# A change to a kernel

A Trainium2 kernel in raw Bass. Each change is traced through the code before it is run; then its result is given, and at the end why.

## The inputs

From the reference program:

~~~python
kernel_name = 'mk_metaformer_d4_conv_nchw256_r4_7f69bf'
~~~

The reference program's inputs, by name, type and shape:

~~~text
x: float32 [16, 64, 16, 16]
L0_conv_memory: float32 [1, 64, 1, 16]
L0_conv_W_qkv: float32 [384, 64]
L0_conv_W_out: float32 [64, 128]
L0_conv_b_out: float32 [64]
L0_conv_ln_g: float32 [64]
L0_conv_ln_b: float32 [64]
L0_ffn_router_w: float32 [8, 64]
L0_ffn_w1: float32 [8, 682, 64]
L0_ffn_w2: float32 [8, 64, 682]
L0_ffn_w3: float32 [8, 682, 64]
L1_conv_q1_w: float32 [32, 32]
L1_conv_q1_b: float32 [32]
L1_conv_q2_w: float32 [32, 32]
L1_conv_q2_b: float32 [32]
L1_conv_k1_w: float32 [32, 32]
L1_conv_k1_b: float32 [32]
L1_conv_k2_w: float32 [32, 32]
L1_conv_k2_b: float32 [32]
L1_conv_v1_w: float32 [32, 32]
L1_conv_v1_b: float32 [32]
L1_conv_v2_w: float32 [32, 32]
L1_conv_v2_b: float32 [32]
L1_conv_proj1_w: float32 [32, 32]
L1_conv_proj1_b: float32 [32]
L1_conv_proj2_w: float32 [32, 32]
L1_conv_proj2_b: float32 [32]
L1_conv_logit_scale: float32 [8, 1, 1]
L1_conv_mlp_w1: float32 [32, 2]
L1_conv_mlp_b1: float32 [32]
L1_conv_mlp_w2: float32 [8, 32]
L1_ffn_gate_w: float32 [64, 8]
L1_ffn_gate_b: float32 [8]
L1_ffn_W1: float32 [8, 64, 128]
L1_ffn_b1: float32 [8, 128]
L1_ffn_W2: float32 [8, 128, 64]
L1_ffn_b2: float32 [8, 64]
L2_conv_W: float32 [64, 64]
L2_conv_bias: float32 [64]
L2_ffn_Wg: float32 [64, 8]
L2_ffn_bg: float32 [8]
L2_ffn_W1: float32 [8, 64, 256]
L2_ffn_b1: float32 [8, 256]
L2_ffn_W2: float32 [8, 256, 64]
L2_ffn_b2: float32 [8, 64]
L3_conv_W: float32 [64, 64, 3, 3]
L3_ffn_router_w: float32 [8, 64]
L3_ffn_w1: float32 [8, 64, 64]
L3_ffn_b1: float32 [8, 64]
L3_ffn_w2: float32 [8, 64, 64]
L3_ffn_b2: float32 [8, 64]
~~~

## The kernel

This version passes the check below. Parts that the changes do not touch are left out, as marked.

~~~python
from contextlib import ExitStack
import numpy as np
import concourse.bass as bass
from concourse import mybir
F32 = mybir.dt.float32
F16 = mybir.dt.float16
BF16 = mybir.dt.bfloat16
ALU = mybir.AluOpType
ACT = mybir.ActivationFunctionType
AX = mybir.AxisListType
P = 128
C = 64
# ... lines 13 to 18 left out
TPG = 4
GROUPS = NT // TPG
# ... lines 21 to 39 left out
TOKEN_SCALE, WEIGHT_SCALE = 1024.0, 64.0
UNSCALE = 1.0 / (TOKEN_SCALE * WEIGHT_SCALE)
# ... lines 42 to 59 left out
        at = self.base + self.k - self.start * self.per
# ... lines 61 to 63 left out
def metaformer(nc, x, ident, wt_rank, selector_d, sort_d, rows_d, slots_d, L0, F0, L1, F1, L2, F2, L3, F3, out):
    ctx = ExitStack()
    with ctx:
# ... lines 67 to 74 left out
        idn = sb("idn", [P, P])
# ... lines 76 to 153 left out
        def norm_stage(eps, stacked=False, prepare=None, beside=None):
# ... lines 155 to 160 left out
            def wide(v, s):
                return v.unsqueeze(2).broadcast_to((P, s.stop - s.start, C))
            with nc.Block() as block:
                if n0 == 0:
                    @block.sync
                    def _(sp):
# ... lines 167 to 169 left out
                        load(sp, "const", idn[:, :], ident)
# ... lines 171 to 177 left out
                        load(sp, "f", ln_rows[:, :, :], L0[4].unsqueeze(0).broadcast_to((P, 3, C)))
# ... lines 179 to 225 left out
                def _(act):
# ... lines 227 to 243 left out
                    if stacked:
                        for k in range(GROUPS):
                            act.wait_ge(s_turned, GROUPS * n0 + k + 1)
                            nc.scalar.activation(x16[0:C, k * GTOK:(k + 1) * GTOK], ps[0:C, k, :], ACT.Copy,
                                                 scale=TOKEN_SCALE).then_inc(s_high, 1)
                        if n0 == 0:
                            nc.scalar.copy(idn_bf[:, :], idn[:, :])
                            nc.scalar.copy(idn16[:, :], idn[:, :])
# ... lines 252 to 272 left out
                def _(pe):
# ... lines 274 to 285 left out
                    for k in range(GROUPS):
                        if k % (GROUPS // 2) == 0:
                            pe.wait_ge(s_scaled, 2 * n0 + k // (GROUPS // 2) + 1)
                        for t in range(TPG):
                            last = nc.tensor.transpose(ps[0:C, k, t * P:(t + 1) * P],
                                                       xn_tok[:, k * TPG + t, :], idn[:, :])
# ... lines 292 to 300 left out
        class GroupNorm:
# ... lines 302 to 309 left out
            def wide(self, row, g):
                return st[:, row, self.tiles(g)].unsqueeze(2).broadcast_to((P, TPG, C))
# ... lines 312 to 340 left out
            def scale(self, dve, g):
# ... lines 342 to 349 left out
            def turn(self, pe, g):
# ... lines 351 to 354 left out
                for t in range(TPG):
                    last = nc.tensor.transpose(ps[0:C, self.bank, t * P:(t + 1) * P], xn_group[:, t, :], idn[:, :])
# ... lines 357 to 359 left out
            def copy(self, act, g):
                act.wait_ge(g_turned, g + (self.n0 + 1))
                if self.stacked:
                    nc.scalar.activation(x16[0:C, self.columns(g)], ps[0:C, self.bank, :], ACT.Copy,
                                         scale=TOKEN_SCALE).then_inc(g_high, 1)
# ... lines 365 to 370 left out
        class GroupNormInPlace(GroupNorm):
# ... lines 372 to 388 left out
            def scale(self, dve, g):
# ... lines 390 to 394 left out
            def turn(self, pe, g):
# ... lines 396 to 399 left out
                for t in range(TPG):
                    last = nc.tensor.transpose(self.turned(g)[:, t * P:(t + 1) * P], xn_tok[:, g * TPG + t, :], idn[:, :])
                last.then_inc(g_turned, 1)
            def copy(self, act, g):
                act.wait_ge(g_turned, g + (self.n0 + 1))
                nc.scalar.activation(x16[0:C, self.columns(g)], self.turned(g), ACT.Copy,
                                     scale=TOKEN_SCALE).then_inc(g_high, 1)
# ... lines 407 to 411 left out
        class SortNorm:
            def __init__(self, n0):
                self.base = 2 * n0
            def wide(self, row, q):
                return st[:, row, quarters[q]].unsqueeze(2).broadcast_to((P, NT // 4, C))
# ... lines 417 to 435 left out
            def scale(self, dve, q):
# ... lines 437 to 439 left out
        def linear_attention():
# ... lines 441 to 476 left out
            with nc.Block() as block:
                @block.scalar
                def _(act):
                    c = act_chain.on(act)
                    act.wait_ge(loaded["f"], want["f"])
                    nc.scalar.activation(qvk16[:, 0, :], qvk_w[:, :], ACT.Copy, scale=WEIGHT_SCALE).then_inc(l0_setup, 1)
# ... lines 483 to 488 left out
                    def exps(g):
                        act.wait_ge(k_max, g + 1)
                        for b in range(2):
                            nc.scalar.activation(k_exp[:, b, 0:N], kp[:, b, :], ACT.Exp, scale=UNSCALE,
# ... lines 493 to 497 left out
                        nc.scalar.activation(q_tok[:, :, :, :], q_tok[:, :, :, :], ACT.Exp,
                                             scale=UNSCALE).then_inc(q_exped, 1)
                    def take_values(g):
                        act.wait_ge(values_ps, g + 1)
                        nc.scalar.activation(v_tok[:, :, :], v_ps, ACT.Copy, scale=UNSCALE).then_inc(v_copied, 1)
# ... lines 503 to 528 left out
                def _(pe):
# ... lines 530 to 548 left out
                    def turn_keys(g):
                        pe.wait_ge(k_exped, g + 1)
                        for b in range(2):
                            for j in range(2):
                                nc.tensor.transpose(ps[:, 3, (2 * b + j) * P:(2 * b + j + 1) * P],
                                                    k_exp[:, b, j * P:(j + 1) * P], idn[:, :])
                            last = nc.tensor.transpose(ps[0:MEM, 4, b * P:(b + 1) * P],
                                                       k_exp[:, b, N:], idn[:, :])
                        last.then_inc(kt_ps, 1)
                    def turn_queries(g):
                        pe.wait_ge(q_ready, g + 1)
                        for t in range(TPG):
                            last = nc.tensor.transpose(ps[:, 7, t * P:(t + 1) * P],
                                                       q_tok[:, t, :, :].rearrange("p h d -> p (h d)"), idn[:, :])
# ... lines 563 to 610 left out
                def _(pool):
                    c = pool_chain.on(pool)
                    pool.wait_ge(loaded["f"], want["f"])
                    def rows(r):
                        return ln_rows[:, r, :].unsqueeze(1).broadcast_to((P, TPG, C))
                    def finish(g):
# ... lines 617 to 628 left out
                        nc.gpsimd.tensor_tensor(y_fin[:, :, :], y_tok[:, 0, :, :],
                                                y_st[:, 3, :].unsqueeze(2).broadcast_to((P, TPG, C)),
# ... lines 631 to 638 left out
                def _(dve):
# ... lines 640 to 646 left out
                    def wide4(v, n=C):
                        return v.unsqueeze(2).broadcast_to((P, TPG, n))
                    def rows(r):
                        return ln_rows[:, r, :].unsqueeze(1).broadcast_to((P, TPG, C))
# ... lines 651 to 663 left out
                    def maxima(g):
# ... lines 665 to 673 left out
                        nc.vector.tensor_tensor(q_tok[:, :, :, :], q_ps,
                                                q_st[:, 0, :, :].unsqueeze(3).broadcast_to((P, TPG, HEADS0, DH0)),
# ... lines 676 to 679 left out
                    def query_ready(g):
                        c.link(nc.vector.reciprocal(q_st[:, 1, :, :], q_st[:, 0, :, :]))
                        nc.vector.tensor_tensor(q_tok[:, :, :, :], q_tok[:, :, :, :],
                                                q_st[:, 1, :, :].unsqueeze(3).broadcast_to((P, TPG, HEADS0, DH0)),
# ... lines 684 to 688 left out
                    def masked(g):
                        dve.wait_ge(ctx_ps, g + 1)
                        nc.vector.tensor_tensor(ctx_t[:, :, :],
                                                ps[:, 5, 0:2 * P].rearrange("p (b d) -> p b d", b=2),
                                                head_mask[:, :].unsqueeze(1).broadcast_to((P, 2, HID0)),
# ... lines 694 to 737 left out
                    sort_norm.scale(dve, 0)
# ... lines 739 to 744 left out
        at = dict.fromkeys(("phase", "tiles", "acts", "ys", "turns", "gated", "added", "chunks", "small"), 0)
# ... lines 746 to 754 left out
        def split_weights(chunks, engines, only=None):
# ... lines 756 to 766 left out
            if act is not None:
                for n, (src, col) in enumerate(chunks):
# ... lines 769 to 773 left out
                    nc.scalar.activation(w16[:, 0, col:col + width], w_stage[:, m % 4 * STAGE:m % 4 * STAGE + width],
                                         ACT.Copy, scale=WEIGHT_SCALE).then_inc(w_high, 1)
# ... lines 776 to 794 left out
        def route(dve, c, bank, gating):
# ... lines 796 to 799 left out
            def wide(v):
                return v.unsqueeze(2).broadcast_to((P, NT, E))
            ranks = rank[:, :].unsqueeze(1).broadcast_to((P, NT, E))
            c.link(nc.vector.tensor_scalar(logits, ps[:, bank, 0:NT * E].rearrange(
                "p (t e) -> p t e", e=E), UNSCALE, None, ALU.mult))
            c.link(nc.vector.tensor_tensor(logits, logits, router_b[:, :].unsqueeze(1).broadcast_to((P, NT, E)),
# ... lines 806 to 837 left out
        def half_wide(v):
            return v.unsqueeze(2).broadcast_to((P, NT // 2, E))
        half_ranks = rank[:, :].unsqueeze(1).broadcast_to((P, NT // 2, E))
# ... lines 841 to 850 left out
        def half_logits(dve, c, h, bank):
# ... lines 852 to 854 left out
            c.link(nc.vector.scalar_tensor_tensor(logits, at_ps, UNSCALE,
                                                  router_b[:, :].unsqueeze(1).broadcast_to((P, NT // 2, E)),
# ... lines 857 to 903 left out
        def late_experts(tiles_per_expert, func, gating, F, norm):
# ... lines 905 to 956 left out
            with nc.Block() as block:
# ... lines 958 to 963 left out
                def _(pe):
# ... lines 965 to 993 left out
                    def turn(p, pair, g):
                        pe.wait_ge(y_copied, pair + y0)
                        for t in range(TPG):
                            last = nc.tensor.transpose(ps[:, y_bank(p, pair), t * P:(t + 1) * P],
                                                       y_sb[:, p % 2, t * P:(t + 1) * P], idn[:, :])
# ... lines 999 to 1012 left out
                def _(act):
                    act.wait_ge(exp_in, p0 + 1)
                    nc.scalar.activation(rt[:, 1, :, :], rt[:, 1, :, :], ACT.Exp).then_inc(exp_done, 1)
                    def hidden(n, count, g):
                        act.wait_ge(h_ps, count + v0)
                        b = expert_tile[n]
                        nc.scalar.activation(hid[:, n % RING, :], ps[:, n % BATCH, :], func,
                                             bias=b1_col[:, b:b + 1], scale=UNSCALE).then_inc(h_act, 1)
# ... lines 1021 to 1039 left out
                def _(dve):
                    c = dve_chain.on(dve)
                    route(dve, c, LOGITS, gating)
                    def add(p, pair, g):
                        tiles = bass.ds(g * TPG, TPG)
                        dve.wait_ge(yt_ps, pair + t0)
                        nc.vector.tensor_tensor(
                            gated[:, :, :, :], ps[:, y_bank(p, pair), :].rearrange("p (t a c) -> p t a c", t=TPG, a=2),
                            gates[:, tiles, 2 * p:2 * p + 2].unsqueeze(3).broadcast_to((P, TPG, 2, C)),
# ... lines 1049 to 1054 left out
                    def step(i, s):
# ... lines 1056 to 1060 left out
                        if (g := group_of(s, i, N_AT + 1)) is not None:
                            norm.scale(dve, g)
# ... lines 1063 to 1067 left out
        def experts(tiles, func, F):
# ... lines 1069 to 1112 left out
            with nc.Block() as block:
                @block.tensor
                def _(pe):
# ... lines 1116 to 1158 left out
                    def step(i, k):
# ... lines 1160 to 1164 left out
                        if (g := group_of(k, i, Y_TURN)) is not None:
# ... lines 1166 to 1168 left out
                            for t in range(TPG):
                                last = nc.tensor.transpose(ps[:, YT, t * P:(t + 1) * P],
                                                           y_sb[:, t * P:(t + 1) * P], idn[:, :])
# ... lines 1172 to 1181 left out
                def _(act):
# ... lines 1183 to 1185 left out
                    def step(i, k):
                        if (tile := tile_of(k, i, 0)) is not None:
                            j, count, g = tile
                            act.wait_ge(h_ps, count + v0)
                            nc.scalar.activation(act_h[:, j % 4, :], ps[:, j % H_BANKS, :], func,
                                                 bias=b1_col[:, j:j + 1], scale=UNSCALE).then_inc(h_act, 1)
# ... lines 1192 to 1244 left out
        def cast_small(act, dve, biases):
            n = at["cast"]
            if act is not None:
                act.wait_ge(loaded["f"], want["f"])
                nc.scalar.activation(router16[:, 0, :], router_w[:, :], ACT.Copy, scale=WEIGHT_SCALE).then_inc(s_cast, 1)
# ... lines 1250 to 1274 left out
        def routed_experts():
# ... lines 1276 to 1287 left out
            def split_high(act, n):
                act.wait_ge(w_loaded[n % 2], 32 * (n // 2 + 1))
                nc.scalar.activation(w16[:, 0, n * CHUNK0:(n + 1) * CHUNK0],
                                     w_stage[:, n % 2 * CHUNK0:(n % 2 + 1) * CHUNK0], ACT.Copy,
                                     scale=WEIGHT_SCALE).then_inc(w_high_e, 1)
# ... lines 1293 to 1362 left out
            with nc.Block() as block:
# ... lines 1364 to 1381 left out
                def _(act):
# ... lines 1383 to 1391 left out
                    nc.scalar.copy(iota16[:, :, :], iota.unsqueeze(2).broadcast_to((P, P, 2)))
                    nc.scalar.activation(turn16[:, :], iota[:, 0:TOPK * NT], ACT.Copy, bias=1.0).then_inc(s_prepared, 1)
# ... lines 1394 to 1403 left out
                    for n in range(LIST_CHUNKS):
                        act.wait_ge(s_hot, n + 1)
                        nc.scalar.activation(coded[:, n % 2, :, 0, :, :], hot_col[:, n % 2, :, :, :], ACT.Copy,
                                             scale=pcol).then_inc(coded_row, 1)
                    for n in range(CHUNKS_FIRST, CHUNKS_BEFORE):
                        split_high(act, n)
                    def silu(b, q, n):
# ... lines 1411 to 1413 left out
                        nc.scalar.activation(act_h[:, n, :], ps[:, H1 + (q + n) % 2, :], ACT.Silu,
                                             scale=UNSCALE).then_inc(h_act, 1)
# ... lines 1416 to 1439 left out
                    for h, s in enumerate(halves):
                        act.wait_ge(y_loaded[h], 32)
                        for t in range(s.start, s.stop):
                            last = nc.scalar.activation(sq[:, t, :], sq[:, t, :], ACT.Copy, scale=gates[:, 1, t:t + 1])
# ... lines 1444 to 1480 left out
                def _(dve):
                    c = dve_chain.on(dve)
                    def wide(v, n):
                        return v.unsqueeze(2).broadcast_to((P, NT // 2, n))
                    def wide_all(v):
                        return v.unsqueeze(2).broadcast_to((P, NT, E))
# ... lines 1487 to 1494 left out
                    sort_norm.scale(dve, 1)
                    sort_norm.scale(dve, 2)
                    low(1)
                    low(2)
                    sort_norm.scale(dve, 3)
# ... lines 1500 to 1508 left out
                    ranks = rank[:, :].unsqueeze(1).broadcast_to((P, NT, E))
# ... lines 1510 to 1535 left out
                    c.link(nc.vector.tensor_tensor(more[:, :, :],
                                                   ps[:, PREFIX, E:2 * E].unsqueeze(2).broadcast_to((P, E, NT // 2)),
                                                   steps.unsqueeze(1).broadcast_to((P, E, NT // 2)), ALU.is_gt))
                    c.link(nc.vector.tensor_reduce(own, more[:, :, :], AX.X, ALU.add))
                    c.link(nc.vector.tensor_tensor(earlier[:, :, :], lower, own.unsqueeze(1).broadcast_to((P, E, E)), ALU.mult))
# ... lines 1541 to 1543 left out
                    c.link(nc.vector.tensor_tensor(rest, ranked, base.unsqueeze(1).broadcast_to((P, NT, E)), ALU.add))
# ... lines 1545 to 1557 left out
                    def of_chunk(v, n, rows):
                        return v[:, n * PER_CHUNK:(n + 1) * PER_CHUNK].rearrange(
                            "p (m n) -> p m n", n=2).unsqueeze(2).broadcast_to((P, PAIRS, rows, 2))
                    def every_pair(rows):
                        return iota16[:, 0:rows, :].unsqueeze(1).broadcast_to((P, PAIRS, rows, 2))
# ... lines 1563 to 1582 left out
                    c.link(nc.vector.tensor_tensor(ends[:, :, :], iota[0:1, 0:NB].unsqueeze(2).broadcast_to((1, NB, E - 1)),
                                                   last_[0:1, 0:E - 1].unsqueeze(1).broadcast_to((1, NB, E - 1)), ALU.is_ge))
# ... lines 1585 to 1598 left out
                    c.link(nc.vector.tensor_tensor(gates[:, :, :], gates[:, :, :],
                                                   inv.unsqueeze(1).broadcast_to((P, TOPK, NT)), ALU.mult))
# ... lines 1601 to 1768 left out
        def attention():
            qkv_w = sbl("qkv_w", [KC, 3 * C])
            proj_w = sbl("proj_w", [KC, C])
            scale = sbl("scale", [P, 2 * HEADS1])
# ... lines 1773 to 1804 left out
            scale_h = scale[:, 0:HEADS1]
            class Beside:
                def sync(self, sp):
                    load(sp, "l1", qkv_w[:, :], L1["qkv_w"])
                    load(sp, "l1", proj_w[:, :], L1["proj_w"])
                    load(sp, "l1", scale[:, :], L1["scale"].unsqueeze(0).broadcast_to((P, 2 * HEADS1)))
                    load_small(sp, F1)
                def vector(self, dve):
# ... lines 1813 to 1815 left out
                    for n in range(3):
                        w = qkv_w[0:C, n * C:(n + 1) * C]
                        nc.vector.tensor_tensor(w, w, idn[0:C, 0:C], ALU.add)
# ... lines 1819 to 1842 left out
            with nc.Block() as block:
# ... lines 1844 to 1918 left out
                def _(dve):
# ... lines 1920 to 1929 left out
                    def invert(p):
# ... lines 1931 to 1937 left out
                        c.link(nc.vector.tensor_tensor(
                            y, y, scale[:, :].unsqueeze(1).broadcast_to((P, 2 * TPG, 2 * HEADS1)), ALU.mult))
                    def split_parts(g):
                        low, part = lows[:, g % 2, :, :], parts[g % 2]
                        tiles = slice(g * TPG, (g + 1) * TPG)
                        c.link(nc.vector.tensor_tensor(
                            low.rearrange("p t (h d) -> p t h d", d=DH1),
                            qk[:, tiles, :].rearrange("p t (h d) -> p t h d", d=DH1),
                            norm[:, 1, tiles, :].unsqueeze(3).broadcast_to((P, TPG, 2 * HEADS1, DH1)), ALU.mult))
# ... lines 1947 to 1976 left out
            pick = idn[:, :].rearrange("p (s v) -> p s v", v=VPAD)[:, :, 0:VW]
# ... lines 1978 to 2010 left out
            with nc.Block() as block:
# ... lines 2012 to 2020 left out
                def _(pe):
# ... lines 2022 to 2037 left out
                    def step(i, k):
# ... lines 2039 to 2046 left out
                        if (unit := units(k, i, 0)) is not None:
                            pe.wait_ge(exped, unit[0] + 2)
                            for u in range(2):
                                for a in range(2):
                                    for m in range(2):
                                        last = nc.tensor.transpose(ps[:, 4 + u, (2 * a + m) * P:(2 * a + m + 1) * P],
                                                                   prob[(k + u) % RING][:, a, m * P:(m + 1) * P], idn[:, :])
# ... lines 2054 to 2080 left out
                        if (b := image(k, i, O_TURN)) is not None:
# ... lines 2082 to 2084 left out
                            for j in range(2):
                                last = nc.tensor.transpose(o_turned(q)[:, j * P:(j + 1) * P],
                                                           o_tok[:, j, :, :].rearrange("p h d -> p (h d)"), idn[:, :])
# ... lines 2088 to 2099 left out
                def _(act):
                    def step(i, k):
                        if (unit := units(k, i, 0)) is not None:
                            act.wait_ge(shifted, unit[0] + 1)
                            for a in range(2):
                                last = nc.scalar.activation(prob[k % RING][:, a, :], prob[k % RING][:, a, :], ACT.Exp,
                                                            bias=nmax[:, k % RING, a:a + 1], scale=-1.0)
# ... lines 2107 to 2121 left out
                def _(pool):
                    c = pool_chain.on(pool)
                    for b in range(B):
# ... lines 2125 to 2128 left out
                        c.link(nc.gpsimd.tensor_tensor(scaled, centred[:, tiles, :],
                                                       st[:, 3, tiles].unsqueeze(2).broadcast_to((P, 2, C)), ALU.mult))
# ... lines 2131 to 2134 left out
                def _(dve):
                    c = dve_chain.on(dve)
                    def step(i, k):
                        if (unit := units(k, i, 0)) is not None:
                            nt, hp = unit[1] // 4, unit[1] % 4
                            if units(k, i, -RING) is not None:
                                dve.wait_ge(pt_ps, unit[0] + (1 - RING))
                            dve.wait_ge(s_ps, unit[0] + 1)
                            dve.sem_inc(scores_seen, 1)
                            for a in range(2):
                                last = nc.vector.tensor_tensor_reduce(
                                    out=prob[k % RING][:, a, :], in0=ps[:, k % SB, a * N:(a + 1) * N],
                                    in1=rel_bias[:, nt, hp + 4 * a, :], scale=1.0, scalar=3e38,
                                    op0=ALU.add, op1=ALU.min, accum_out=nmax[:, k % RING, a:a + 1])
                            last.then_inc(shifted, 1)
                        if (unit := units(k, i, -5)) is not None and k % 2:
                            dve.wait_ge(pt_ps, unit[0] + 1)
                            nc.vector.tensor_copy(prob_t[:, (k - 5) % 4, :], ps[:, 4, :]).then_inc(pt_dve, 1)
                        if (b := image(k, i, O_HEADS)) is not None:
                            dve.wait_ge(o_ps, b + 1)
                            nc.vector.tensor_copy(o_heads[:, :], ps[:, 6 + (k - O_HEADS) // UPI % 2, :]
                                                  ).then_inc(heads_copied, 1)
                        if (b := image(k, i, O_NORM)) is not None:
                            view = o_view((k - O_NORM) // UPI % 2)
                            dve.wait_ge(view_ps, b + 1)
                            nc.vector.reciprocal(inv_sum[:, :], view[:, :, DH1]).then_inc(sums_inverted, 1)
                            dve.wait_ge(sums_inverted, b + 1)
                            nc.vector.tensor_tensor(o_tok[:, :, :, :].rearrange("p t h d -> p (t h) d"), view[:, :, 0:DH1],
                                                    inv_sum[:, :].unsqueeze(2).broadcast_to((P, 2 * HEADS1, DH1)),
                                                    ALU.mult).then_inc(o_ready, 1)
                        if (b := image(k, i, O_ADD)) is not None:
                            dve.wait_ge(out_ps, b + 1)
                            xb = x_tok[:, bass.ds(b * 2, 2), :]
                            nc.vector.tensor_tensor(xb, xb, o_out((k - O_ADD) // UPI % 2), ALU.add).then_inc(out_added, 1)
                        if (b := image(k, i, O_CENTRE)) is not None:
                            tiles = bass.ds(b * 2, 2)
                            dve.wait_ge(out_added, b + 1)
                            nc.vector.tensor_reduce(st[:, 0, tiles], x_tok[:, tiles, :], AX.X, ALU.add,
                                                    negate=True).then_inc(tokens_summed, 1)
                            dve.wait_ge(tokens_summed, b * 2 + 1)
                            nc.vector.scalar_tensor_tensor(
                                centred[:, tiles, :], st[:, 0, tiles].unsqueeze(2).broadcast_to((P, 2, C)), 1.0 / C,
                                x_tok[:, tiles, :], ALU.mult, ALU.add).then_inc(s_centred, 1)
                        if (b := image(k, i, O_VARIANCE)) is not None:
                            tiles = bass.ds(b * 2, 2)
                            dve.wait_ge(s_squared, b + (norm0 + 1))
                            nc.vector.tensor_reduce(st[:, 1, tiles], tok_sq[:, (k - O_VARIANCE) // UPI % 2, :, :],
                                                    AX.X, ALU.add).then_inc(tokens_summed, 1)
                            dve.wait_ge(tokens_summed, b * 2 + 2)
                            nc.vector.tensor_scalar(st[:, 2, tiles], st[:, 1, tiles], TOKEN_SCALE ** -2 / C,
                                                    1e-5 * TOKEN_SCALE ** -2, ALU.mult, ALU.add).then_inc(s_var, 1)
                    stream(dve, step, first=2)
        image_o_ps, image_o_copied, image_ot_ps, image_added = (
            sem(f"image_{n}") for n in ("o_ps", "o_copied", "ot_ps", "added"))
        images = dict(convolution=GROUPS, added=0)
        def similarity():
            map_w = sbl("map_w", [KC, C])
            x_two = sbl("x2_two", [P, 2, GTOK])
            ones = sbl("x2_ones", [P, P])
            inv_sq = sbl("inv_sq", [P, NT])
            diag = sbl("inv_sq_diag", [P, 2, TPG, P])
            tx = sbl("tx", [P, 2, TPG, C])
            dots = sbl("dots", [P, TPG, N])
            dots_sq = sbl("dots_sq", [P, 2, TPG, N])
            inv = sbl("inv_norms", [P, TPG, N])
            o_ch = sbl("o2_ch", [P, N])
            squared, inverted, x_doubled, diag_ready, inv_ps, inv_taken, dot_ps, relu_square = (
                sem(f"l2_{n}") for n in ("squared", "inverted", "x_doubled", "diag_ready", "inv_ps", "inv_taken",
                                         "dot_ps", "relu_square"))
            tx_ps, tx_copied, sim = (sem(f"l2_{n}") for n in ("tx_ps", "tx_copied", "sim"))
            o_ps, o_copied, ot_ps, added_o = image_o_ps, image_o_copied, image_ot_ps, image_added
            norm = GroupNormInPlace(1e-5, [5] * 5 + [0, 1, 2])
            STEPS = GROUPS + 4
            CHUNKS = len(chunks_of(F2))
            PREPARE = (1, 2)
            firsts = [slice(0, TPG), slice(TPG, NT)]
            with nc.Block() as block:
                @block.sync
                def _(sp):
                    load(sp, "maps", map_w[:, :], L2)
                    load_small(sp, F2)
                    prepare_experts(F2, sp=sp)
                @block.gpsimd
                def _(pool):
# ... lines 2219 to 2246 stand in the diff
                            act.wait_ge(relu_square, 2 * g)
                        nc.scalar.activation(dots[:, :, :], ps[:, g % 2 * 2:g % 2 * 2 + 2, :].rearrange(
                            "p b (t n) -> p (b t) n", n=N), ACT.Relu).then_inc(relu_square, 1)
                        if g >= 2:
                            act.wait_ge(o_ps, g - 1)
                        act.wait_ge(relu_square, 2 * g + 1)
                        nc.scalar.activation(dots_sq[:, g % 2, :, :], dots[:, :, :], ACT.Square).then_inc(relu_square, 1)
                    def mapped(g):
                        act.wait_ge(tx_ps, g + 1)
                        nc.scalar.copy(tx[:, g % 2, :, :], ps[:, 6, 0:TPG * C].rearrange("p (t c) -> p t c", t=TPG)
# ... lines 2257 to 2275 stand in the diff
                        if 0 <= s - 1 < GROUPS:
                            norm.square(act, s - 1)
                        if s in PREPARE:
                            for n in range(CHUNKS):
                                if n * 2 // CHUNKS == PREPARE.index(s):
                                    split_weights(chunks_of(F2), (None, act, None), only=n)
                        if s == PREPARE[-1]:
                            cast_small(act, None, False)
                @block.tensor
                def _(pe):
                    def products(g):
                        cols = slice(g * GTOK, (g + 1) * GTOK)
                        x_one = xn_ch[0:C, cols]
                        pe.wait_ge(x_doubled, g + 1)
                        if g >= 2:
                            pe.wait_ge(relu_square, 2 * (g - 2) + 1)
                        for j in range(2):
                            nc.tensor.matmul(ps[:, g % 2 * 2, j * N:(j + 1) * N], x_one[:, j * P:(j + 1) * P],
                                             x_one[:, 0:N], start=True, stop=True)
                            last = nc.tensor.matmul(ps[:, g % 2 * 2 + 1, j * N:(j + 1) * N],
                                                    x_two[C:P, g % 2, N + j * P:N + (j + 1) * P],
                                                    x_two[C:P, g % 2, N:2 * N], start=True, stop=True)
                        last.then_inc(dot_ps, 1)
                    def inverse(g):
                        pe.wait_ge(diag_ready, g + 1)
                        if g >= 1:
                            pe.wait_ge(inv_taken, g)
                        nc.tensor.matmul(ps[:, 4, :], ones[:, :], diag[:, g % 2, :, :].rearrange("p t n -> p (t n)"),
                                         start=True, stop=True).then_inc(inv_ps, 1)
                    def mapped(g):
                        if g >= 1:
                            pe.wait_ge(tx_copied, g)
                        for t in range(TPG):
                            last = nc.tensor.matmul(ps[:, 6, t * C:(t + 1) * C],
                                                    xn_ch[:, g * GTOK + t * P:g * GTOK + (t + 1) * P],
                                                    map_w[:, :], start=True, stop=True)
                        last.then_inc(tx_ps, 1)
                    def turn(g):
                        pe.wait_ge(o_copied, g + 1)
                        if g >= 1:
                            pe.wait_ge(added_o, g)
                        for j in range(2):
                            last = nc.tensor.transpose(ps[:, 7, N + j * P:N + (j + 1) * P],
                                                       o_ch[:, j * P:(j + 1) * P], idn[:, :])
                        last.then_inc(ot_ps, 1)
                    def out(g):
                        pe.wait_ge(tx_copied, g + 1)
                        pe.wait_ge(sim, g + 1)
                        pe.sem_inc(pe_passed, 1)
                        for j in range(2):
                            for b in range(2):
                                last = nc.tensor.matmul(ps[b * C:(b + 1) * C, 7, 0:N], tx[:, g % 2, 2 * b + j, :],
                                                        dots_sq[:, g % 2, 2 * b + j, :], start=(j == 0), stop=(j == 1),
                                                        skip_group_check=True)
                        last.then_inc(o_ps, 1)
                    products(0)
                    products(1)
                    inverse(0)
                    pe.wait_ge(loaded["maps"], want["maps"])
                    mapped(0)
                    for s in range(STEPS):
                        if 0 <= s - 1 < GROUPS:
                            turn(s - 1)
                        if s + 1 < GROUPS:
                            inverse(s + 1)
                            mapped(s + 1)
                        if s + 2 < GROUPS:
                            products(s + 2)
                        if 0 <= s - 3 < GROUPS:
                            norm.turn(pe, s - 3)
                        if s < GROUPS:
                            out(s)
                @block.vector
                def _(dve):
                    c = dve_chain.on(dve)
                    nc.vector.memset(ones[:, :], 1.0).then_inc(inverted, 1)
                    def invert(n):
                        tiles = firsts[n]
                        dve.wait_ge(squared, n + 1)
                        c.link(nc.vector.tensor_reduce(inv_sq[:, tiles], sq[:, tiles, :], AX.X, ALU.add))
                        c.link(nc.vector.tensor_scalar(inv_sq[:, tiles], inv_sq[:, tiles], 1e-30, None, ALU.max))
                        nc.vector.reciprocal(inv_sq[:, tiles], inv_sq[:, tiles]).then_inc(inverted, 1)
                        dve.wait_ge(inverted, n + 2)
                    def scale_rows(g):
                        dve.wait_ge(inv_ps, g + 1)
                        if g >= 1:
                            dve.wait_ge(sim, g)
                        for b in range(2):
                            last = nc.vector.tensor_tensor(
                                inv[:, 2 * b:2 * b + 2, :],
                                ps[:, 4, b * N:(b + 1) * N].unsqueeze(1).broadcast_to((P, 2, N)),
                                inv_sq[:, g * TPG + 2 * b:g * TPG + 2 * b + 2].unsqueeze(2).broadcast_to((P, 2, N)),
# ... lines 2368 to 2385 left out
                    for s in range(STEPS + 1):
                        if s < GROUPS:
                            scale_rows(s)
                        if 0 <= s - 3 < GROUPS:
                            norm.scale(dve, s - 3)
# ... lines 2391 to 2412 left out
        def convolution():
# ... lines 2414 to 2433 left out
            with nc.Block() as block:
# ... lines 2435 to 2476 left out
                def _(pe):
                    pe.wait_ge(w_ready, 1)
                    def turn(g):
                        pe.wait_ge(o_copied, n0 + g + 1)
                        for j in range(2):
                            last = nc.tensor.transpose(ps[:, OB[g % 3], N + j * P:N + (j + 1) * P],
                                                       o_ch[:, g % 2, j * P:(j + 1) * P], idn[:, :])
# ... lines 2484 to 2508 left out
                def _(dve):
# ... lines 2510 to 2527 left out
                    for s in range(1, STEPS + 1):
                        if 0 <= s - 3 < GROUPS:
                            norm.scale(dve, s - 3)
# ... lines 2531 to 2580 left out
def layouts(a):
# ... lines 2582 to 2585 left out
    def diag(a_, b_):
# ... lines 2587 to 2594 left out
    before = (np.arange(E)[:, None] > np.arange(E)[None]).astype(f).reshape(1, -1)
# ... lines 2596 to 2623 left out
    def qkv(n):
        return rows(diag(a[f"L1_conv_{n}1_w"].T, a[f"L1_conv_{n}2_w"].T),
# ... lines 2626 to 2660 left out
def build(nc, d, out, scratch, rows, slots):
    metaformer(
# ... lines 2663 to 2665 left out
        dict(qkv_w=d["l1_qkv"], proj_w=d["l1_proj"], scale=d["l1_scale"], tab=d["l1_tab"],
# ... lines 2667 to 2687 left out
~~~

## The check

Each version is built for the chip and then run in the instruction-level simulator with its race detector on. The run must end, and the outputs must be finite and agree with the reference within bounds. A version can fail by a data race, a semaphore race, a deadlock, NaN or inf, wrong values, a read of memory that it has not written, or a refusal by the build. The simulator fills memory that was never written with NaN and refuses most reads of bytes that still belong to an earlier tile. The race detector takes semaphore waits and drains, with what follows from them, as order. Queue order serves between TensorE's matmuls and transposes, except in the row-tile case below; on another engine it does not order a compute instruction's write after an earlier compute instruction's read, whatever the distance. It also counts as data races, when nothing orders them, two engines on one PSUM bank and 32-partition quadrant, reads included; two matmuls from different row tiles of one tiling mode into one bank and quadrant; and two Pool instructions in which different Q7 cores both read or both write the same 16 partitions, the cores being counted from each operand's start partition. A wait on an engine's compute instruction covers its earlier compute instructions. Most reads of SBUF or PSUM bytes last written under another tensor's name are refused, padding included.

## Change 1, to the kernel above

~~~diff
--- before.py
+++ after.py
@@ -2219,28 +2219,30 @@
                     def double(g):
                         nc.gpsimd.tensor_copy(x_two[C:P, g % 2, :],
                                               xn_ch[0:C, g * GTOK:(g + 1) * GTOK]).then_inc(x_doubled, 1)
+                    def diagonal(g):
+                        if g >= 2:
+                            pool.wait_ge(inv_ps, g - 1)
+                        pool.wait_ge(inverted, 2 if g == 0 else 3)
+                        nc.gpsimd.tensor_tensor(
+                            diag[:, g % 2, :, :], idn[:, :].unsqueeze(1).broadcast_to((P, TPG, P)),
+                            inv_sq[:, g * TPG:(g + 1) * TPG].unsqueeze(2).broadcast_to((P, TPG, P)),
+                            ALU.mult).then_inc(diag_ready, 1)
                     double(0)
                     double(1)
+                    diagonal(0)
+                    diagonal(1)
                     for s in range(STEPS):
                         if s + 2 < GROUPS:
                             pool.wait_ge(dot_ps, s + 1)
                             if s >= 3:
                                 norm.powered(pool, s - 3)
                             double(s + 2)
+                            diagonal(s + 2)
                         if 0 <= s - 2 < GROUPS:
                             pool.wait_ge(x_doubled, min(s + 3, GROUPS))
                             norm.power(pool, s - 2)
                 @block.scalar
                 def _(act):
-                    def diagonal(g):
-                        if g >= 2:
-                            act.wait_ge(inv_ps, g - 1)
-                        act.wait_ge(inverted, 2 if g == 0 else 3)
-                        for t in range(TPG):
-                            n = g * TPG + t
-                            last = nc.scalar.activation(diag[:, g % 2, t, :], idn[:, :], ACT.Copy,
-                                                        scale=inv_sq[:, n:n + 1])
-                        last.then_inc(diag_ready, 1)
                     def square_dots(g):
                         act.wait_ge(dot_ps, g + 1)
                         if g >= 1:
@@ -2257,19 +2259,14 @@
                                        ).then_inc(tx_copied, 1)
                     for tiles in firsts:
                         nc.scalar.activation(sq[:, tiles, :], xn_tok[:, tiles, :], ACT.Square).then_inc(squared, 1)
-                    diagonal(0)
                     square_dots(0)
                     mapped(0)
-                    diagonal(1)
                     for s in range(STEPS + 1):
                         if 0 <= s - 1 < GROUPS:
                             act.wait_ge(o_ps, s)
                             nc.scalar.copy(o_ch[:, :], ps[:, 7, 0:N]).then_inc(o_copied, 1)
                         if s + 1 < GROUPS:
                             square_dots(s + 1)
-                        if s + 2 < GROUPS:
-                            diagonal(s + 2)
-                        if s + 1 < GROUPS:
                             mapped(s + 1)
                         if 0 <= s - 3 < GROUPS:
                             norm.copy(act, s - 3)
~~~

### Trace

1. The diff, hunk by hunk.
- Hunk 1, Pool: adds `diagonal(g)` as one `nc.gpsimd.tensor_tensor` that writes `diag[:, g % 2, :, :]` from `idn` and `inv_sq`. It waits on `inv_ps` and `inverted` and increments `diag_ready`. It is called as `diagonal(0)` and `diagonal(1)` after the two doubles, and as `diagonal(s + 2)` after `double(s + 2)`.
- Hunk 1, ScalarE: removes the old `diagonal`, with its waits on `inv_ps` and `inverted`.
- Hunk 2, ScalarE: removes the three call sites; `mapped(s + 1)` joins the `if` of `square_dots(s + 1)`.

2. Sizes. `GroupNormInPlace(1e-5, [5] * 5 + [0, 1, 2])` lists 8 banks, which points to GROUPS = 8, NT = 32 and STEPS = 12. TPG is 4, and `diag` is [128, 2, 4, 128] in fp32.

3. Are the operands legal? All three are fp32 in SBUF, so Pool touches no PSUM. The output slot is [128, 4, 128]. `idn` is broadcast along t and `inv_sq[:, 4g:4g+4]` along the last dimension, both to (128, 4, 128). Element [p, t, n] is idn[p, n] × inv_sq[p, 4g+t], the product that the activation with `scale=inv_sq[:, n:n + 1]` formed. Both broadcasts step 0 in later dimensions only, and dim 0 stays the partition. The values reaching `inverse(g)` are unchanged.

4. Is there a conflict between Q7 cores in `diagonal` itself? Every operand starts at partition 0 and spans 128. Core k reads and writes partitions 16k to 16k+15 of `idn`, `inv_sq` and `diag`. The neighbour `double` is different: counted from each start partition, cores 0 to 3 read `xn_ch[0:64]` and write `x_two[64:128]`. The check's rule names two Pool instructions in which different cores both write the same 16 partitions. Under that count, `double` writes partitions 64 to 79 with core 0, and `diagonal` writes partitions 64 to 79 with core 4. The tensors differ, but the rule as worded speaks of partitions. This stays open for step 5.

5. Is `double` ordered against `diagonal`? The existing line `pool.wait_ge(x_doubled, min(s + 3, GROUPS))` stands before `norm.power(pool, s - 2)`, and `norm.powered(pool, s - 3)` stands before `double(s + 2)`. The body of `power` is left out. In the printed lines `double` touches only `xn_ch` and `x_two`, which a power on norm statistics has no visible reason to share. The two waits fence every `double` from every `power` in both directions, which fits a rule counted by partitions and not by bytes. The Trainium skill, GPSIMD Engine Reference, states that consecutive Pool instructions are no barrier between cores: a core begins the next instruction while others still work on the previous one. Program order therefore gives nothing, and an order must come from a wait or an explicit drain.

6. Prologue on Pool: `double(0)`, `double(1)`, then `diagonal(0)` with `pool.wait_ge(inverted, 2)`. The chain behind `inverted` is as follows. DVE's memset of `ones` gives 1. `invert(0)` waits for `squared` ≥ 1, from ScalarE's first Square, and its reciprocal gives 2. With `diagonal` gone from ScalarE, those Squares are its first printed instructions and wait on nothing from Pool. No link passes through `x_doubled`, so `diagonal(0)` is unordered against `double(0)` and `double(1)`. The two write partitions 64 to 127 with cores 4 to 7 against cores 0 to 3. The reads match core for core, since both start at partition 0, so the conflict lies in the writes.

7. The loop. At s = 0, `pool.wait_ge(dot_ps, 1)` comes first, then `double(2)`. `dot_ps` 1 follows `products(0)`, which waited only for `x_doubled` ≥ 1, so it says nothing of `diagonal(0)` or `diagonal(1)`, and `double(2)` is unordered after them. Then `diagonal(2)` waits for `inv_ps` ≥ 1 and `inverted` ≥ 3. `inverse(0)` follows `products(1)`, which covers `x_doubled` 2 but not the increment of `double(2)`, which is 3. At s = 3, `double(5)` is followed by `diagonal(5)` with `inv_ps` ≥ 4. `inverse(3)` is issued at PE s = 2 after `products(3)`, covering `x_doubled` 4, while `double(5)` gives 6. At s = 5, `double(7)` gives 8, and `diagonal(7)` waits for `inv_ps` ≥ 6, which covers `x_doubled` 6. Each trip repeats the unordered pair.

8. Data order on `diag` and `inv_sq`. The reuse of a `diag` slot is closed by `pool.wait_ge(inv_ps, g - 1)`: count g−1 is `inverse(g-2)`, the reader of that slot. The read by PE is closed by `pe.wait_ge(diag_ready, g + 1)`, with one increment per group in Pool order. For `inv_sq`, value 2 covers tiles 0 to 3 for g = 0 and value 3 covers tiles 4 to 31. `inverted` has DVE as its only incrementer. `idn` was loaded in the first norm stage, blocks earlier, under its own name.

9. Can it deadlock? `diagonal(1)` needs `invert(1)`, which needs the second Square, and that is unconditional. The place of `invert(1)` in DVE's order is among the left-out lines. `products(s+2)` at PE step s needs `double(s+2)`, which needs `dot_ps` ≥ s+1, already given. `diagonal(s+2)` needs `inverse(s)`, issued at PE step s−1. PE step s+1 needs `diag_ready` ≥ s+3 from Pool step s. `norm.power(s-2)` comes after `diagonal(s+2)` in the same step, and ScalarE's `norm.square(act, s - 1)` depends on work of earlier groups. The printed lines hold no cycle.

10. Waits that leave ScalarE. `inverted` ≥ 3 placed ScalarE after DVE's reads of `sq` and its writes of `inv_sq`, and `inv_ps` placed it after `inverse`. ScalarE no longer touches `diag` or `inv_sq`. A later rewrite of `sq` by `norm.square` is left out of the print. Even so, `act.wait_ge(o_ps, s)` at s = 1 follows `out(0)` and `inverse(1)`, hence `diag_ready` 2 and `inverted` 3, which restores that order through PE. `square_dots` and `mapped` keep their own waits on `dot_ps`, `relu_square`, `o_ps` and `tx_ps`, and banks 0 to 3 and 6 stay guarded by them.

11. Weighing. The operands, values, slot reuse and counts close, and no deadlock shows. The remaining fault is the pair `double` and `diagonal`, which write partitions 64 to 127 with different cores and have no wait between them, first in the prologue and on every schedule. The doubt is whether the detector applies the rule across different tensors; the wording of the rule and the kernel's own fences around `power` suggest that it does. The forecast is a data race between `double(1)` or `double(0)` and `diagonal(0)`.

Verdict before the run: it fails with a data race (chance of passing: 17 in 100).

### Result

The version failed with a data race.

~~~text
RaceCondition: Serialization hazard (Pool instruction with Q7 core 0 writing SBUF partitions 64-79 then Pool instruction with Q7 core 4 writing SBUF partitions 64-79): the earlier instruction is Pool instruction #331 and engine Pool is only synchronized with Pool instructions through #329 when the current instruction issues; two Q7 cores both reading, or both writing, the same 16 SBUF partitions at the same time can corrupt data and hang the Pool engine (seen on trn2 hardware). Make the Pool engine wait for the earlier instruction's completion before it issues the current one.
Earlier instruction:
I-16054 :  PL TensorCopy out=[dt.float32@x2_two_stage5_set+66048:[[1024, 64], [1, 512]]] in=[dt.float32@xn_ch_sb_set+512:[[4096, 64], [1, 512]]]  update:S[l2_x_doubled]++1
Current instruction:
I-16056 :  PL TensorTensor wait:S[l2_inverted]>=2 out=[dt.float32@inv_sq_diag_stage5_set:[[1024, 128], [1, 512]]] in=[dt.float32@idn_sb_set:[[128, 128], [0, 4], [1, 128]], dt.float32@inv_sq_stage5_set:[[32, 128], [1, 4], [0, 128]]] op=AluOpType.mult  update:S[l2_diag_ready]++1
~~~

## Trying a fix

Steps 6 and 7 found it: Pool #331 is `double(1)`, the current instruction `diagonal(0)`, cores 0 and 4 on partitions 64-79, synchronized only through #329. Waits on `x_doubled` before `diagonal` and on `diag_ready` before each later `double` must order both directions.

~~~diff
--- before.py
+++ after.py
@@ -2230,4 +2230,5 @@
                     double(0)
                     double(1)
+                    pool.wait_ge(x_doubled, 2)
                     diagonal(0)
                     diagonal(1)
@@ -2237,5 +2238,7 @@
                             if s >= 3:
                                 norm.powered(pool, s - 3)
+                            pool.wait_ge(diag_ready, s + 2)
                             double(s + 2)
+                            pool.wait_ge(x_doubled, s + 3)
                             diagonal(s + 2)
                         if 0 <= s - 2 < GROUPS:
~~~

Before `double(s + 2)` exactly s + 2 diagonals are issued, and after it s + 3 doubles, so each new count is reached by Pool instructions already issued and cannot deadlock. Both directions are fenced, in the prologue and in the loop. `norm.power` likely starts at partition 0, like `diagonal`, and its wait before the next `double` remains. The left-out lines may still hide a second fault, such as an order that ScalarE's removed waits gave; the printed chains suggest otherwise. Chance of passing: 86 in 100.

The patched version passed the check.

The run confirms that the added waits end the race and that no second fault shows in the simulator; the patched version was not run on a chip. No run tested the prologue wait and the loop waits apart, so neither is proven alone. The patch cures the fault and keeps `diagonal` on Pool. It gives up the overlap of `double` and `diagonal` between cores. That `norm.power` starts at partition 0 is a guess at left-out lines.

## Why change 1 failed

The rule comes from the check and the message: two unsynchronised Pool instructions may not both read, or both write, the same 16 SBUF partitions from different Q7 cores, whatever the tensors; here both write. Before the change `diagonal` ran on ScalarE, and `pool.wait_ge(x_doubled, min(s + 3, GROUPS))` and likely `norm.powered` kept `double` apart from `norm.power`. The message says that this can corrupt data and hang the Pool engine on trn2, so harm on a chip is possible; the version was not run on one.

The trace in hindsight. Steps 4 to 6 decided it, with step 6 showing that no path to `inverted` passes through `x_doubled`. The result settles the doubt of step 11: the rule holds across tensors. Of the two candidates there, the source offset +512 points to `double(1)`. Step 2 inferred GROUPS = 8, borne out by the pitches 32 and 4096. Steps 5, 9 and 10 rested on left-out lines (`power`, `powered`, the place of `invert(1)`, `norm.square`). The failing run stopped before the loop pairs of step 7; the patched version fences them.

To carry over. When work moves onto Pool, compare the start partitions of its operands with those of neighbouring Pool instructions, on other tensors too. Where different cores would both read, or both write, the same 16 partitions, look for a wait on the earlier instruction's completion, in both directions round the loop.
